# A change to a kernel

A Trainium2 kernel in raw Bass for eight cores. Each change is traced through the code before it is run; then its result is given, and at the end why.

## The inputs

From the reference program:

~~~python
kernel_name = 'mk_adaln_d1_jaxref_r4_1b4b87'
~~~

The reference program's inputs, by name, type and shape, before any split over the cores:

~~~text
L0_attn_x: float32 [8, 512, 512]
L0_attn_Wk: float32 [512, 512]
L0_attn_Wv: float32 [512, 512]
L0_attn_Wr: float32 [512, 512]
L0_attn_Wo: float32 [512, 512]
L0_attn_time_decay: float32 [16, 32]
L0_attn_time_first: float32 [16, 32]
L0_ffn_w_gate_up: float32 [4096, 512]
L0_ffn_w_proj: float32 [512, 2048]
L0_c: float32 [8, 512]
L0_wmod: float32 [512, 3072]
~~~

## The kernel

This version passes the check below. Parts that the changes do not touch are left out, as marked.

~~~python
import math
from contextlib import ExitStack
import concourse.bass as bass
from concourse import mybir
F32 = mybir.dt.float32
F32R = mybir.dt.float32r
BF16 = mybir.dt.bfloat16
ALU = mybir.AluOpType
ACT = mybir.ActivationFunctionType
CORES = 8
P = 128
T = 512
D = 512
HID = 2048
KD = D // P
TT = T // P
HALF = T // 2
GROUP = 64
NJ = HID // P
BLOCK = 1024
PIECE = 512
N_MOD = 6 * KD
RING_MOD = 4
RING_RAW = 3
RING_GU = 6
RING_Q = 8
RING_SCALE = 4
RING_HID = 3
LN_EPS = 1e-5
DEN_EPS = 1e-6
W_MIN, W_MAX = math.exp(-10.0), math.exp(10.0)
RMS_EPS = 2.0 ** -23
SCALE_MIN = 1.0011717677116394e-08
SA = tuple(2 * k for k in range(KD))
CA = tuple(2 * k + 1 for k in range(KD))
GA, SB, CB, GB = (tuple(range(2 * KD + n * KD, 3 * KD + n * KD)) for n in range(4))
BLOCKS = [("gu", 0), ("gu", 1)]
for i in range(NJ // 2 - 1):
    BLOCKS += [("gu", 2 * i + 2), ("proj", i), ("gu", 2 * i + 3)]
BLOCKS += [("proj", NJ // 2 - 1)]
POSITION = {blk: q for q, blk in enumerate(BLOCKS)}
N_BLOCKS = len(BLOCKS)
ATTN_BLOCKS = 5
LAST_BY_DMA = NJ - 4
PLACED = (0, 1, N_BLOCKS - 1)
PIECES = 3
SINGLE = 3
N_PAIRS = (N_BLOCKS - SINGLE - 1) // 2
LAST_UNIT = SINGLE + N_PAIRS
STEPS_BEFORE = 2 * (ATTN_BLOCKS + 1) + 1
GB_BESIDE = {4: GB[:2], 5: GB[2:]}
GATE_BESIDE = 10
POOL_OUT = (1,)
VECTOR_OUT = (0, 2, 3)
KVR_PARTS = [(c, ws) for c in (0, 1) for ws in (slice(0, 1), slice(1, 3))] + [(c, slice(0, 3)) for c in range(2, KD)]
T1_BANKS = (0, 1, 2, 7)
KVR_BANKS = ((3, 4, 5), (0, 1, 2))
Y_BANKS = (4, 5, 3, 6)
BCAST_BANK = 6
MEAN_BANK = 7
T2_BANKS = ((0, 1), (2, 3))
UP_BANKS = (4, 5, 6)
HOLD_BANKS = (6, 2)
C_BANK = 6
WARM_UP, WARM_UP_AGAIN = 70, 12
def attn_ffn_block(nc, x, c_row, wmod_t, w_kvr, w_o, blocks, decay_in, first_in, out):
    x_v = x.rearrange("(t p) d -> t p d", p=P)
    out_v = out.rearrange("(t p) d -> t p d", p=P)
    wmod_v = wmod_t.rearrange("(i n) p d -> i p n d", n=2)
    with ExitStack() as ctx:
        def sem(name):
            return ctx.enter_context(nc.semaphore(name))
        def keep(name, shape, dt, stack=ctx):
            return stack.enter_context(nc.sbuf_tensor(name, shape, dt))
        bank = [ctx.enter_context(nc.psum_tensor(f"bank{n}", [P, PIECE], F32)) for n in range(8)]
        with ExitStack() as early:
            kvr_hi = keep("kvr_hi", [P, KD, 3, KD, P], F32R, early)
            kvr_raw = keep("kvr_raw", [P, KD, 3, KD, P], F32, early)
        with ExitStack() as early:
            keep("kvr_hi_again", [P, KD, 3, KD, P], F32, early)
            kvr_lo = keep("kvr_lo", [P, KD, 3, KD, P], F32R, early)
        wq_proj = keep("wq_proj", [P, NJ // 2, 2, PIECE], F32R)
        h2 = keep("h2", [P, 2, KD, T], F32R)
        with ExitStack() as early:
            hf = keep("hf", [P, KD, T], F32, early)
        q_sign_first = keep("q_sign_first", [P, 4, BLOCK], BF16)
        with ExitStack() as early:
            wo_raw = keep("wo_raw", [P, KD, D], F32, early)
        q_sign_last = keep("q_sign_last", [P, 2, BLOCK], BF16)
        q_abs_last = keep("q_abs_last", [P, 2, BLOCK], BF16)
        with ExitStack() as early:
            keep("h_first", [P, 2, KD, T], F32, early)
            xn1 = keep("xn1", [P, TT, D], F32, early)
        with ExitStack() as early:
            keep("h_and_rw", [P, 16 * T], F32, early)
            kw = keep("kw", [P, 2, T], F32, early)
            er = keep("er", [P, 2, T], F32, early)
            den = keep("den", [P, 2, T], F32, early)
            num = keep("num", [P, 2, T], F32, early)
        with ExitStack() as early:
            h = keep("h", [P, 2, KD, T], F32R, early)
            rw = keep("rw", [P, KD, T], F32, early)
            keep("rw_again", [P, KD, T], F32, early)
        xn2 = keep("xn2", [P, TT, D], F32)
        h2f = keep("h2f", [P, KD, HALF], F32)
        sg = keep("sg", [P, 2, T], F32)
        hid_s = keep("hid_s", [P, RING_HID, 2, T], F32R)
        hid = keep("hid", [P, 2, T], F32)
        hid_sq = keep("hid_sq", [P, 2, T], F32)
        ssq = keep("ssq", [P, T], F32)
        gb_rows = keep("gb_rows", [P, D], F32)
        wq_gu = keep("wq_gu", [P, RING_GU, KD, 2, P], F32R)
        wmod_sb = keep("wmod_sb", [P, RING_MOD, 2, D], F32)
        xs = keep("xs", [P, TT, D], F32)
        wv = keep("wv", [P, T], F32)
        with ExitStack() as early:
            c_one = keep("c_one", [1, D], F32, early)
        raw = keep("raw", [P, RING_RAW, BLOCK], F32)
        q_abs = keep("q_abs", [P, RING_Q - 2, BLOCK], BF16)
        q_sign = keep("q_sign", [P, 2, BLOCK], BF16)
        q_scale = keep("q_scale", [P, RING_SCALE, BLOCK], BF16)
        q_mask = keep("q_mask", [P, 2, BLOCK], BF16)
        c_silu = keep("c_silu", [P, D], F32)
        ga_rows = keep("ga_rows", [P, D], F32)
        ident = keep("ident", [P, P], F32)
        ones = keep("ones", [P, P], F32)
        diag = keep("diag", [P, KD, P], F32)
        group_mean = keep("group_mean", [P, P], BF16)
        mod = keep("mod", [P, N_MOD], F32)
        sign = keep("sign", [P, 2, KD], F32)
        minus_half = keep("minus_half", [P, TT], F32)
        silu_table = keep("silu_table", [P, 1], F32)
        decay = keep("decay", [P, KD], F32)
        first = keep("first", [P, KD], F32)
        ln_st = keep("ln_st", [P, 2 * TT, 6], F32)
        ln_mv = keep("ln_mv", [P, 2 * TT, 2], F32)
# ... lines 137 to 154 left out
        c_ready = sem("c_ready")
        decay1 = sem("decay1")
        decay_ready = sem("decay_ready")
        mod_done = sem("mod_done")
        gate_step = sem("gate_step")
        diag_ready = sem("diag_ready")
        bcast_filled = sem("bcast_filled")
        bcast_read = sem("bcast_read")
        ln_stats = sem("ln_stats")
        ln_step = sem("ln_step")
        ln_var = sem("ln_var")
        ln_rstd = sem("ln_rstd")
        xn_ready = sem("xn_ready")
        t1_filled = sem("t1_filled")
        t2_filled = sem("t2_filled")
        hf_ready = sem("hf_ready")
        h_hi_ready = sem("h_hi_ready")
        h_lo_ready = sem("h_lo_ready")
        h2f_ready = sem("h2f_ready")
        shift_ready = sem("shift_ready")
        xn2_ready = sem("xn2_ready")
        h2_hi_ready = sem("h2_hi_ready")
        h2_lo_ready = sem("h2_lo_ready")
        kvr_hi_ready = sem("kvr_hi_ready")
        kvr_lo_ready = sem("kvr_lo_ready")
        kvr_filled = sem("kvr_filled")
        exp_ready = sem("exp_ready")
        er_ready = sem("er_ready")
        clip_done = sem("clip_done")
        first_done = sem("first_done")
        den_done = sem("den_done")
        er1_ready = sem("er1_ready")
        wv_ready = sem("wv_ready")
        num_done = sem("num_done")
        prod_done = sem("prod_done")
        rec_done = sem("rec_done")
        rwf_ready = sem("rwf_ready")
        wo_scaled = sem("wo_scaled")
        y_filled = sem("y_filled")
        x2_ready = sem("x2_ready")
        abs_ready = sem("abs_ready")
        sign_ready = sem("sign_ready")
        mean_filled = sem("mean_filled")
        mean_read = sem("mean_read")
        scale_ready = sem("scale_ready")
        rest_ready = sem("rest_ready")
        mask_ready = sem("mask_ready")
        value_ready = sem("value_ready")
        masked = sem("masked")
        signed_ready = sem("signed_ready")
        placed = sem("placed")
        wq_landed = [sem(f"wq_landed{i}") for i in range(RING_Q)]
        up_filled = sem("up_filled")
        silu_ready = sem("silu_ready")
        hid_ready = sem("hid_ready")
        hi_ready = sem("hi_ready")
        lo_ready = sem("lo_ready")
        sq_ready = sem("sq_ready")
        sq_added = [sem(f"sq_added{i}") for i in range(2)]
        down_done = sem("down_done")
        sq_joined = sem("sq_joined")
        ssq_filled = sem("ssq_filled")
        ms_ready = sem("ms_ready")
        inv_ready = sem("inv_ready")
        out_filled = sem("out_filled")
        out_scaled = sem("out_scaled")
        vector_out_ready = sem("vector_out_ready")
        pool_out_ready = sem("pool_out_ready")
        def gu_place(j):
            return (j + 2) % RING_GU
        def wait_wq(engine, q):
            if q in PLACED:
                engine.wait_ge(placed, PLACED.index(q) + 1)
            else:
                rounds = len([b for b in range(q % RING_Q, q + 1, RING_Q) if b not in PLACED])
                engine.wait_ge(wq_landed[q % RING_Q], rounds * 16)
        def quantized_place(engine, q):
            kind, n = BLOCKS[q]
            if kind == "gu":
                if n >= RING_GU:
                    engine.wait_ge(up_filled, 2 * (n - RING_GU) + 2)
                return wq_gu[:, gu_place(n)].rearrange("p k g n -> p (k g n)")
            engine.wait_ge(kvr_filled, 3 * KD)
            return wq_proj[:, n].rearrange("p a n -> p (a n)")
        def beside(j, first, count):
            return range(min(first + PIECES * j, count), min(first + PIECES * (j + 1), count))
        def pieces_beside(j):
            return beside(j, 2 * ATTN_BLOCKS, 2 * N_BLOCKS)
        def unit_of(q):
            return q if q < SINGLE else min(SINGLE + (q - SINGLE) // 2, LAST_UNIT)
        def abs_block(q):
            place = (q + 1) % RING_Q
            return q_abs[:, place] if place < RING_Q - 2 else q_abs_last[:, place - RING_Q + 2]
        def sign_block(q):
            place = (q + 1) % RING_Q
            if place < 4:
                return q_sign_first[:, place]
            return q_sign[:, place - 4] if place < 6 else q_sign_last[:, place - 6]
        def unit_range(n, ring):
            if n < SINGLE:
                return n + 1, n + 2
            if n == LAST_UNIT:
                return N_BLOCKS % ring, N_BLOCKS % ring + 1
            first = (SINGLE + 2 * (n - SINGLE) + 1) % ring
            return first, first + 2
        def abs_unit(n):
            lo, hi = unit_range(n, RING_Q)
            rows = q_abs[:, lo:hi] if lo < RING_Q - 2 else q_abs_last[:, lo - RING_Q + 2:hi - RING_Q + 2]
            return rows.rearrange("p a n -> p (a n)")
        def sign_unit(n):
            lo, hi = unit_range(n, RING_Q)
            if lo < 4:
                rows = q_sign_first[:, lo:hi]
            elif lo < 6:
                rows = q_sign[:, lo - 4:hi - 4]
            else:
                rows = q_sign_last[:, lo - 6:hi - 6]
            return rows.rearrange("p a n -> p (a n)")
        def scale_unit(n):
            lo, hi = unit_range(n, RING_SCALE)
            return q_scale[:, lo:hi].rearrange("p a n -> p (a n)")
        def mask_unit(n):
            return q_mask[:, 0:(2 if SINGLE <= n < LAST_UNIT else 1)].rearrange("p a n -> p (a n)")
        def parts_beside(j):
            return range(9 * j // 4 + 1, min(9 * (j + 1) // 4, 3 * N_PAIRS) + 1)
        def columns_2_bank(n, k):
            return bank[T2_BANKS[n][k // 2]][:, (k % 2) * HALF:(k % 2 + 1) * HALF]
        def sq_sum(j):
            return (ssq, wv)[j % 2][:]
        def half_of(rows, k, n):
            return rows[:, k, n * HALF:(n + 1) * HALF]
        block = ctx.enter_context(nc.Block())
        @block.sync
        def _(sp):
            def load_wmod(i):
                if i >= RING_MOD:
                    sp.wait_ge(mod_done, 2 * (i - RING_MOD) + 2)
                sp.dma_start(wmod_sb[:, i % RING_MOD], wmod_v[i]).then_inc(wmod_in[i % RING_MOD], 16)
            def load_kvr(n):
                c, ws = KVR_PARTS[n]
                sp.dma_start(kvr_raw[:, c, ws], w_kvr[c][:, ws]).then_inc(kvr_in[n], 16)
            def load_raw(q):
                if q >= RING_RAW:
                    sp.wait_ge(sign_ready, q - RING_RAW + 1)
                sp.dma_start(raw[:, q % RING_RAW], blocks[q]).then_inc(raw_in[q % RING_RAW], 16)
            sp.dma_start(c_one[:], c_row).then_inc(c_in, 16)
            for t in range(TT):
                sp.dma_start(xs[:, t], x_v[t]).then_inc(x_in[t], 16)
            load_wmod(0)
            load_kvr(0)
            load_wmod(1)
            load_kvr(1)
            load_wmod(2)
            load_wmod(3)
            sp.dma_start(decay[:], decay_in).then_inc(cols_in, 16)
            sp.dma_start(first[:], first_in).then_inc(cols_in, 16)
            load_kvr(2)
            load_kvr(3)
            load_kvr(4)
            sp.wait_ge(c_filled, 1)
            load_raw(0)
            load_wmod(4)
            load_wmod(5)
            load_kvr(5)
            load_raw(1)
            load_wmod(6)
            load_wmod(7)
            sp.dma_start(wo_raw[:], w_o).then_inc(wo_in, 16)
            load_raw(2)
            load_wmod(8)
            load_wmod(9)
            for q in range(3, N_BLOCKS):
                load_raw(q)
                if q == ATTN_BLOCKS + 2:
                    load_wmod(10)
                    load_wmod(11)
            for n, t in enumerate(VECTOR_OUT):
                sp.wait_ge(vector_out_ready, n + 1)
                sp.dma_start(out_v[t], xs[:, t]).then_inc(out_out, 16)
                if n == 0:
                    sp.wait_ge(pool_out_ready, 1)
                    sp.dma_start(out_v[POOL_OUT[0]], xs[:, POOL_OUT[0]]).then_inc(out_out, 16)
            sp.wait_ge(out_out, TT * 16)
        @block.tensor
        def _(pe):
            def mean_of_groups(q, piece):
                pe.wait_ge(abs_ready, q + 1)
                if 2 * q + piece > 0:
                    pe.wait_ge(mean_read, 2 * q + piece)
                if (q, piece) == divmod(pieces_beside(GATE_BESIDE).start, 2):
                    pe.wait_ge(bcast_read, 2)
                nc.tensor.matmul(bank[MEAN_BANK][:], group_mean[:], abs_block(q)[:, piece * PIECE:(piece + 1) * PIECE],
                                 start=True, stop=True).then_inc(mean_filled, 1)
            def broadcast_gate(n, into):
                pe.wait_ge(diag_ready, (n + 1) * KD)
                for k in range(KD):
                    mm = nc.tensor.matmul(bank[into][:, k * P:(k + 1) * P], ones[:], diag[:, k, :],
                                          start=True, stop=True)
                mm.then_inc(bcast_filled, 1)
            def kvr_part(c, w):
                return [n for n, (cn, ws) in enumerate(KVR_PARTS) if cn == c and ws.start <= w < ws.stop][0]
            def first_product(k, w):
                if k == 0 and w < 2:
                    pe.wait_ge(kvr_in[w], 16)
                mm = nc.tensor.matmul(bank[KVR_BANKS[0][w]][:], kvr_raw[:, 0, w, k, :], hf[:, k, :],
                                      start=k == 0, stop=k == KD - 1)
                if k == KD - 1:
                    mm.then_inc(kvr_filled, 1)
            def first_kvr_tiles():
                for k in (0, 1):
                    pe.wait_ge(hf_ready, k + 1)
                    first_product(k, 0)
                    first_product(k, 1)
                for k in (2, 3):
                    pe.wait_ge(hf_ready, k + 1)
                    first_product(k, 0)
                first_product(2, 1)
                first_product(3, 1)
                for k in range(KD):
                    first_product(k, 2)
            def kvr_tile(c, w):
                into = bank[KVR_BANKS[c % 2][w]]
                products = ((0, 0), (0, 1), (1, 0))
                for hp, wp in products:
                    if hp == 0 and w == KVR_PARTS[kvr_part(c, w)][1].start:
                        if wp:
                            pe.wait_ge(kvr_lo_ready, kvr_part(c, w) - 1)
                        else:
                            pe.wait_ge(kvr_hi_ready, kvr_part(c, w) - 1)
                    for k in range(KD):
# ... lines 385 to 390 left out
            def project(t, c):
                mm = nc.tensor.matmul(bank[Y_BANKS[t]][:], rw[:, c, t * P:(t + 1) * P], wo_raw[:, c, :],
                                      start=c == 0, stop=c == KD - 1)
                if c == KD - 1:
                    mm.then_inc(y_filled, 1)
            def rows_2(n):
                for t in (0, 1):
                    pe.wait_ge(xn2_ready, 2 * n + t + 1)
                    for k in range(KD):
                        into = bank[T2_BANKS[n][k // 2]]
                        col = (k % 2) * HALF + t * P
                        mm = nc.tensor.transpose(into[:, col:col + P], xn2[:, 2 * n + t, k * P:(k + 1) * P], ident[:])
                        if t == 1:
                            mm.then_inc(t2_filled, 1)
            def up_tile(n, amid=()):
                j, g = divmod(n, 2)
                wait_wq(pe, POSITION["gu", j])
                if n >= 3:
                    pe.wait_ge(hid_ready if (n - 3) % 2 else silu_ready, (n - 3) // 2 + 1)
                for part in range(2):
                    for k in range(KD):
                        mm = nc.tensor.matmul(bank[UP_BANKS[n % 3]][:], wq_gu[:, gu_place(j), k, g, :], h2[:, part, k, :],
                                              start=(part == 0 and k == 0), stop=(part == 1 and k == KD - 1))
                    if part == 0:
                        for q, piece in amid:
                            mean_of_groups(q, piece)
                mm.then_inc(up_filled, 1)
            def first_tiles(half, part):
                tokens = slice(half * HALF, (half + 1) * HALF)
                for k in range(KD):
                    pe.wait_ge((h2_hi_ready, h2_lo_ready)[part], half * KD + k + 1)
                    if half == 0 and part == 0 and k == 0:
                        wait_wq(pe, POSITION["gu", 0])
                    for g in range(2):
                        mm = nc.tensor.matmul(bank[UP_BANKS[g]][:, tokens], wq_gu[:, gu_place(0), k, g, :],
                                              h2[:, part, k, tokens], start=(part == 0 and k == 0),
                                              stop=(part == 1 and k == KD - 1))
                        if half == 1 and part == 1 and k == KD - 1:
                            mm.then_inc(up_filled, 1)
            def down_tile(j, t):
                for part in range(2):
                    mm = nc.tensor.matmul(bank[t][:], hid_s[:, j % RING_HID, part, t * P:(t + 1) * P],
                                          wq_proj[:, j // 2, j % 2, :],
                                          start=(j == 0 and part == 0), stop=(j == NJ - 1 and part == 1))
                return mm
            def wait_down(j):
                wait_wq(pe, POSITION["proj", j // 2])
                pe.wait_ge(lo_ready, j + 1)
            def sum_tokens(squares):
                for s in range(TT):
                    mm = nc.tensor.matmul(bank[MEAN_BANK][:, s:s + 1], squares[:, s * P:(s + 1) * P], ones[:, 0:1],
                                          start=s == 0, stop=s == TT - 1)
                return mm
            def hold_clock(count, into):
                for _ in range(count):
                    nc.tensor.matmul(bank[into][:, 0:P], group_mean[:], group_mean[:], start=True, stop=True)
            pe.wait_ge(consts, 5)
            pe.wait_ge(silu_c, 1)
            nc.tensor.matmul(bank[C_BANK][:], ones[0:1, :], c_one[:], start=True, stop=True).then_inc(c_filled, 1)
            hold_clock(WARM_UP, HOLD_BANKS[1])
            for t in range(TT):
                pe.wait_ge(xn_ready, t + 1)
                for k in range(KD):
                    mm = nc.tensor.transpose(bank[T1_BANKS[k]][:, t * P:(t + 1) * P], xn1[:, t, k * P:(k + 1) * P], ident[:])
                    if t == TT - 1:
                        mm.then_inc(t1_filled, 1)
            hold_clock(WARM_UP_AGAIN, KVR_BANKS[0][0])
            first_kvr_tiles()
            for c in range(1, KD):
                for w in range(3):
                    if c >= 2:
                        pe.wait_ge((exp_ready, er_ready, wv_ready)[w], c - 1)
                    kvr_tile(c, w)
                    if (c, w) == (1, 2):
                        mean_of_groups(0, 0)
                    if (c, w) == (2, 0):
                        mean_of_groups(0, 1)
                        broadcast_gate(0, BCAST_BANK)
                    if c == 2 and w > 0:
                        mean_of_groups(1, w - 1)
            pe.wait_ge(exp_ready, KD - 1)
            pe.wait_ge(er_ready, KD - 1)
            pe.wait_ge(wv_ready, KD - 1)
            pe.wait_ge(bcast_read, 1)
            for c in range(KD):
                pe.wait_ge(wo_scaled, c + 1)
                pe.wait_ge(rwf_ready, c + 1)
                for t in range(TT):
                    project(t, c)
                if c == 1:
                    mean_of_groups(2, 0)
                if c == 2:
                    mean_of_groups(2, 1)
            mean_of_groups(3, 0)
            rows_2(0)
            mean_of_groups(3, 1)
            pe.wait_ge(x2_ready, 2)
            first_tiles(0, 0)
            first_tiles(0, 1)
            rows_2(1)
            mean_of_groups(4, 0)
            first_tiles(1, 0)
            first_tiles(1, 1)
            mean_of_groups(4, 1)
            for j in range(NJ):
                pieces = [divmod(p, 2) for p in pieces_beside(j)]
                sooner = 1 if j == 1 else 0
                if j > 0:
                    up_tile(2 * j, pieces[:sooner])
                if j == GATE_BESIDE:
                    pe.wait_ge(mean_read, pieces_beside(j).start)
                    broadcast_gate(1, MEAN_BANK)
                    sooner = -1
                for q, piece in pieces[sooner:sooner + 1] if sooner >= 0 else ():
                    mean_of_groups(q, piece)
                if j > 0:
                    up_tile(2 * j + 1)
                for q, piece in pieces[0:1] if sooner < 0 else pieces[sooner + 1:2]:
                    mean_of_groups(q, piece)
                if j >= 2:
                    wait_down(j - 2)
                    for t in range(TT):
                        mm = down_tile(j - 2, t)
                        if t == 1:
                            for q, piece in pieces[sooner + 2:sooner + 3] if sooner < 0 else pieces[2:3]:
                                mean_of_groups(q, piece)
                    mm.then_inc(down_done, 1)
                    for q, piece in pieces[2:3] if sooner < 0 else ():
                        mean_of_groups(q, piece)
                else:
                    for q, piece in pieces[2:3]:
                        mean_of_groups(q, piece)
            wait_down(NJ - 2)
            for t in range(TT):
                down_tile(NJ - 2, t)
            pe.wait_ge(bcast_read, 2)
            pe.wait_ge(sq_joined, NJ - LAST_BY_DMA)
            sum_tokens(ssq[:]).then_inc(ssq_filled, 1)
            wait_down(NJ - 1)
            for t in range(TT):
                down_tile(NJ - 1, t).then_inc(out_filled, 1)
        @block.scalar
        def _(act):
            def magnitude(q):
                act.wait_ge(raw_in[q % RING_RAW], (q // RING_RAW + 1) * 16)
                if q >= RING_Q:
                    wait_wq(act, q - RING_Q)
                if (q + 1) % RING_Q == RING_Q - 2:
                    act.wait_ge(y_filled, TT)
                nc.scalar.activation(abs_block(q), raw[:, q % RING_RAW], ACT.Abs).then_inc(abs_ready, 1)
            def sign_of(q):
                if q == 0:
                    act.wait_ge(kvr_filled, 3)
                    act.wait_ge(h_lo_ready, KD)
                nc.scalar.activation(sign_block(q), raw[:, q % RING_RAW], ACT.Sign).then_inc(sign_ready, 1)
            def abs_and_sign(q):
                magnitude(q)
                sign_of(q)
            def take_mean(q, piece):
                act.wait_ge(mean_filled, 2 * q + piece + 1)
                if q >= RING_SCALE and piece == 0:
                    act.wait_ge(value_ready, unit_of(q - RING_SCALE) + 1)
                nc.scalar.activation(q_scale[:, (q + 1) % RING_SCALE, piece * PIECE:(piece + 1) * PIECE],
                                     bank[MEAN_BANK][:], ACT.Copy).then_inc(mean_read, 1)
            def split_hi(n):
                c, ws = KVR_PARTS[n]
                act.wait_ge(kvr_in[n], 16)
                nc.scalar.activation(kvr_hi[:, c, ws], kvr_raw[:, c, ws], ACT.Copy).then_inc(kvr_hi_ready, 1)
            def take_gate(n, rows, into):
                act.wait_ge(bcast_filled, n + 1)
                nc.scalar.activation(rows[:], bank[into][:], ACT.Copy).then_inc(bcast_read, 1)
            act.wait_ge(consts, 5)
            act.wait_ge(c_in, 16)
            nc.scalar.activation(c_one[:], c_one[:], ACT.Silu).then_inc(silu_c, 1)
            act.wait_ge(c_filled, 1)
            nc.scalar.activation(c_silu[:], bank[C_BANK][:], ACT.Copy).then_inc(c_ready, 1)
            nc.scalar.activation(silu_table[:], minus_half[:, 0:1], ACT.Exp)
            def columns(k):
                act.wait_ge(t1_filled, k + 1)
                act.wait_ge(mod_done, 2 * k + 2)
                nc.scalar.activation(hf[:, k, :], bank[T1_BANKS[k]][:], ACT.Identity, scale=mod[:, CA[k]:CA[k] + 1],
                                     bias=mod[:, SA[k]:SA[k] + 1]).then_inc(hf_ready, 1)
            def columns_hi(k):
                act.wait_ge(hf_ready, k + 1)
                nc.scalar.activation(h[:, 0, k, :], hf[:, k, :], ACT.Copy).then_inc(h_hi_ready, 1)
            columns(0)
            columns_hi(0)
            columns(1)
            columns_hi(1)
            columns(2)
            columns_hi(2)
            columns(3)
            columns_hi(3)
            split_hi(2)
            split_hi(3)
            act.wait_ge(cols_in, 32)
            nc.scalar.activation(decay[:], decay[:], ACT.Exp).then_inc(decay1, 1)
            nc.scalar.activation(first[:], first[:], ACT.Exp).then_inc(decay_ready, 1)
            act.wait_ge(decay1, 1)
            nc.scalar.activation(decay[:], decay[:], ACT.Exp, scale=-1.0).then_inc(decay_ready, 1)
            def exp_k(c):
                act.wait_ge(kvr_filled, 3 * c + 1)
                if c >= 2:
                    act.wait_ge(wv_ready, c - 1)
                nc.scalar.activation(kw[:, c % 2, :], bank[KVR_BANKS[c % 2][0]][:], ACT.Exp).then_inc(exp_ready, 1)
            def exp_r(c):
                act.wait_ge(kvr_filled, 3 * c + 2)
                if c >= 2:
                    act.wait_ge(prod_done, c - 1)
                e = er[:, c % 2, :]
                nc.scalar.activation(e, bank[KVR_BANKS[c % 2][1]][:], ACT.Exp, scale=-1.0).then_inc(er_ready, 1)
                act.wait_ge(er_ready, c + 1)
                nc.scalar.activation(e, e, ACT.Copy, bias=1.0).then_inc(er1_ready, 1)
            def diagonals(n, cols):
                act.wait_ge(gate_step, 4 * n + 4)
                if n > 0:
                    act.wait_ge(bcast_filled, n)
                for k in range(KD):
                    nc.scalar.activation(diag[:, k, :], ident[:], ACT.Copy,
                                         scale=mod[:, cols[k]:cols[k] + 1]).then_inc(diag_ready, 1)
            exp_k(0)
            exp_r(0)
            split_hi(4)
            exp_k(1)
            exp_r(1)
            abs_and_sign(0)
            split_hi(5)
            take_mean(0, 0)
            diagonals(0, GA)
            exp_k(2)
            take_mean(0, 1)
            take_gate(0, ga_rows, BCAST_BANK)
            abs_and_sign(1)
            exp_r(2)
            take_mean(1, 0)
            take_mean(1, 1)
            abs_and_sign(2)
            exp_k(3)
            exp_r(3)
            abs_and_sign(3)
            take_mean(2, 0)
            abs_and_sign(4)
            take_mean(2, 1)
            nc.scalar.activation(silu_table[:], decay[:, 0:1], ACT.Silu)
            def columns_2(n, k, out, done):
                act.wait_ge(t2_filled, n * KD + 2 * (k // 2) + 2)
                act.wait_ge(mod_done, CB[k] + 1)
                nc.scalar.activation(out, columns_2_bank(n, k), ACT.Identity, scale=mod[:, CB[k]:CB[k] + 1],
                                     bias=mod[:, SB[k]:SB[k] + 1]).then_inc(done, 1)
            def normalize_half(n):
                act.wait_ge(shift_ready, n + 1)
                for t in (2 * n, 2 * n + 1):
                    nc.scalar.activation(xn2[:, t, :], xs[:, t], ACT.Identity, scale=rstd[:, TT + t:TT + t + 1],
                                         bias=shift[:, t:t + 1]).then_inc(xn2_ready, 1)
            for n in range(2):
                normalize_half(n)
                if n == 0:
                    take_mean(3, 0)
                else:
                    abs_and_sign(5)
                for k in range(KD):
                    columns_2(n, k, half_of(h2[:, 0], k, n), h2_hi_ready)
                for k in range(KD):
                    if n > 0:
                        act.wait_ge(h2_lo_ready, k + 1)
                    columns_2(n, k, h2f[:, k, :], h2f_ready)
                if n == 0:
                    take_mean(3, 1)
            take_mean(4, 0)
            def split_hid(j):
                act.wait_ge(hid_ready, j + 1)
                if j >= RING_HID:
                    act.wait_ge(down_done, j - RING_HID + 1)
                nc.scalar.activation(hid_s[:, j % RING_HID, 0, :], hid[:, j % 2, :], ACT.Copy).then_inc(hi_ready, 1)
            def square(j):
                if j == 1:
                    act.wait_ge(num_done, KD)
                if 4 <= j < LAST_BY_DMA + 3:
                    act.wait_ge(sq_added[j % 2], (j // 2 - 1) * 16)
                if j >= LAST_BY_DMA + 3:
                    act.wait_ge(sq_joined, j - LAST_BY_DMA - 1)
                nc.scalar.activation(sq_sum(j) if j < 2 else hid_sq[:, j % 2, :], hid[:, j % 2, :],
                                     ACT.Square).then_inc(sq_ready, 1)
            def weight_step(u):
                (sign_of if u % 2 else magnitude)(u // 2)
            for j in range(NJ):
                pieces = [divmod(p, 2) for p in pieces_beside(j)]
                steps = list(beside(j, STEPS_BEFORE, 2 * N_BLOCKS))
                if j == 1:
                    take_mean(*pieces[0])
                act.wait_ge(up_filled, 2 * j + 1)
                if j >= 2:
                    act.wait_ge(hid_ready, j - 1)
                nc.scalar.activation(sg[:, j % 2, :], bank[UP_BANKS[2 * j % 3]][:], ACT.Silu).then_inc(silu_ready, 1)
                if j == 0:
                    take_mean(4, 1)
                    magnitude(6)
                if j == GATE_BESIDE:
                    take_gate(1, gb_rows, MEAN_BANK)
                for q, piece in pieces[0:1] if j != 1 else ():
                    take_mean(q, piece)
                for u in steps[0:1]:
                    weight_step(u)
                for q, piece in pieces[1:2]:
                    take_mean(q, piece)
                if j == GATE_BESIDE - 1:
                    diagonals(1, GB)
                if j > 0:
                    split_hid(j - 1)
                if j > 0:
                    square(j - 1)
                for q, piece in pieces[2:3]:
                    take_mean(q, piece)
                for u in steps[1:3]:
                    weight_step(u)
            split_hid(NJ - 1)
            square(NJ - 1)
        @block.vector
        def _(dve):
            nc.vector.memset(minus_half[:], -0.5).then_inc(consts, 1)
            nc.vector.memset(ones[:], 1.0).then_inc(consts, 1)
            nc.vector.memset(group_mean[:], 0.0).then_inc(mean_zero, 1)
            dve.wait_ge(mean_zero, 1)
            nc.vector.memset(group_mean[0:GROUP, 0:GROUP], 1.0 / GROUP).then_inc(consts, 1)
            nc.vector.memset(group_mean[GROUP:P, GROUP:P], 1.0 / GROUP).then_inc(consts, 1)
            def row_stats(s, rows):
                nc.vector.bn_stats(ln_st[:, s, :], rows).then_inc(ln_stats, 1)
            def variance(lo, hi):
                dve.wait_ge(ln_stats, hi)
                for s in range(lo, hi):
                    nc.vector.bn_aggr(ln_mv[:, s, :], ln_st[:, s, :]).then_inc(ln_step, 1)
                dve.wait_ge(ln_step, hi)
                nc.vector.tensor_scalar(ln_ve[:, lo:hi], ln_mv[:, lo:hi, 1], LN_EPS, None, ALU.add).then_inc(ln_var, 1)
            def normalize(s, dst, rows):
                nc.vector.tensor_scalar(dst, rows, ln_mv[:, s, 0:1], rstd[:, s:s + 1],
                                        ALU.subtract, ALU.mult).then_inc(xn_ready, 1)
            def modulation(n, start=0.0):
                dve.wait_ge(wmod_in[n // 2 % RING_MOD], (n // 2 // RING_MOD + 1) * 16)
                w = wmod_sb[:, n // 2 % RING_MOD, n % 2, :]
                nc.vector.tensor_tensor_reduce(w, w, c_silu[:], 1.0, start, ALU.mult, ALU.add,
                                               mod[:, n:n + 1]).then_inc(mod_done, 1)
            def clamp(n, cols):
                gate, s = mod[:, cols[0]:cols[-1] + 1], sign[:, n, :]
                nc.vector.tensor_scalar(s, gate, 0.0, 2.0, ALU.is_ge, ALU.mult).then_inc(gate_step, 1)
                dve.wait_ge(gate_step, 4 * n + 1)
                nc.vector.tensor_scalar(s, s, -1.0, None, ALU.add).then_inc(gate_step, 1)
                dve.wait_ge(gate_step, 4 * n + 2)
                nc.vector.tensor_tensor(gate, gate, s, ALU.mult).then_inc(gate_step, 1)
                dve.wait_ge(gate_step, 4 * n + 3)
                nc.vector.scalar_tensor_tensor(out=gate, in0=gate, scalar=0.25, in1=s, op0=ALU.max,
                                               op1=ALU.mult).then_inc(gate_step, 1)
            def last_block(n):
                return n if n < SINGLE else min(SINGLE + 2 * (n - SINGLE) + 1, N_BLOCKS - 1)
            def clamp_scale(n):
                dve.wait_ge(mean_read, 2 * last_block(n) + 2)
                nc.vector.tensor_scalar(scale_unit(n), scale_unit(n), SCALE_MIN, None, ALU.max).then_inc(scale_ready, 1)
            def rest(n):
                dve.wait_ge(scale_ready, n + 1)
                nc.vector.tensor_tensor(scale_unit(n), scale_unit(n), abs_unit(n), ALU.subtract).then_inc(rest_ready, 1)
            def edge(n):
                dve.wait_ge(rest_ready, n + 1)
                nc.vector.tensor_tensor(mask_unit(n), scale_unit(n), abs_unit(n), ALU.is_lt).then_inc(mask_ready, 1)
            def value(n):
                dve.wait_ge(rest_ready, n + 1)
                nc.vector.tensor_tensor(abs_unit(n), abs_unit(n), scale_unit(n), ALU.add).then_inc(value_ready, 1)
            def mask(n):
                dve.wait_ge(mask_ready, n + 1)
                dve.wait_ge(value_ready, n + 1)
                nc.vector.tensor_tensor(abs_unit(n), abs_unit(n), mask_unit(n), ALU.mult).then_inc(masked, 1)
            def signed(n):
                dve.wait_ge(masked, n + 1)
                dve.wait_ge(sign_ready, last_block(n) + 1)
                nc.vector.tensor_tensor(abs_unit(n), abs_unit(n), sign_unit(n), ALU.mult).then_inc(signed_ready, 1)
            def signed_in_place(n):
                dst = quantized_place(dve, last_block(n))
                dve.wait_ge(masked, n + 1)
                dve.wait_ge(sign_ready, last_block(n) + 1)
                nc.vector.tensor_tensor(dst, abs_unit(n), sign_unit(n), ALU.mult).then_inc(placed, 1)
            def quantize_part(u):
                pair, third = divmod(u, 3)
                n = SINGLE + pair
                if third == 0:
                    mask(n - 1)
                    signed(n - 1)
                elif third == 1:
                    clamp_scale(n)
                    rest(n)
                else:
                    edge(n)
                    value(n)
            for n in range(2):
                for t in (2 * n, 2 * n + 1):
                    dve.wait_ge(x_in[t], 16)
                    row_stats(t, xs[:, t])
                variance(2 * n, 2 * n + 2)
            for n in range(2):
                dve.wait_ge(ln_rstd, n + 1)
                for t in (2 * n, 2 * n + 1):
                    normalize(t, xn1[:, t, :], xs[:, t, :])
# ... lines 790 to 803 left out
            def weights_and_den(c):
                k_w = kw[:, c % 2, :]
                dve.wait_ge(exp_ready, c + 1)
                nc.vector.tensor_scalar(k_w, k_w, W_MIN, W_MAX, ALU.max, ALU.min).then_inc(clip_done, 1)
                dve.wait_ge(clip_done, c + 1)
                nc.vector.tensor_tensor(k_w[:, 0:1], k_w[:, 0:1], first[:, c:c + 1], ALU.mult).then_inc(first_done, 1)
                dve.wait_ge(first_done, c + 1)
                if c >= 2:
                    dve.wait_ge(rwf_ready, c - 1)
                nc.vector.tensor_tensor_scan(den[:, c % 2, :], decay[:, c:c + 1].to_broadcast([P, T]), k_w, 0.0,
                                             ALU.mult, ALU.add).then_inc(den_done, 1)
            def numerator(c):
                dve.wait_ge(kvr_filled, 3 * c + 3)
                nc.vector.tensor_tensor(wv[:], bank[KVR_BANKS[c % 2][2]][:], kw[:, c % 2, :], ALU.mult).then_inc(wv_ready, 1)
                dve.wait_ge(wv_ready, c + 1)
                nc.vector.tensor_tensor_scan(num[:, c % 2, :], decay[:, c:c + 1].to_broadcast([P, T]), wv[:], 0.0,
                                             ALU.mult, ALU.add).then_inc(num_done, 1)
            def denominator(c):
                d = den[:, c % 2, :]
                dve.wait_ge(er1_ready, c + 1)
                dve.wait_ge(den_done, c + 1)
                nc.vector.scalar_tensor_tensor(out=d, in0=d, scalar=DEN_EPS, in1=er[:, c % 2, :], op0=ALU.add,
                                               op1=ALU.mult).then_inc(prod_done, 1)
                dve.wait_ge(prod_done, c + 1)
                nc.vector.reciprocal(d, d).then_inc(rec_done, 1)
            def quotient(c):
                dve.wait_ge(rec_done, c + 1)
                dve.wait_ge(num_done, c + 1)
                nc.vector.tensor_tensor(rw[:, c, :], num[:, c % 2, :], den[:, c % 2, :], ALU.mult).then_inc(rwf_ready, 1)
            for c in range(KD):
# ... lines 834 to 839 left out
                if c == 0:
                    denominator(c)
                    numerator(c)
                else:
                    numerator(c)
                    denominator(c)
# ... lines 846 to 855 left out
            def residual(t):
                dve.wait_ge(y_filled, t + 1)
                nc.vector.tensor_tensor(xs[:, t], bank[Y_BANKS[t]][:], xs[:, t], ALU.add).then_inc(x2_ready, 1)
            def stats_2(t):
                dve.wait_ge(x2_ready, t + 1)
                row_stats(TT + t, xs[:, t])
            def row_shift(n):
                dve.wait_ge(ln_rstd, 3 + n)
                rows = slice(TT + 2 * n, TT + 2 * n + 2)
                nc.vector.scalar_tensor_tensor(out=shift[:, 2 * n:2 * n + 2], in0=ln_mv[:, rows, 0], scalar=-1.0,
                                               in1=rstd[:, rows], op0=ALU.mult, op1=ALU.mult).then_inc(shift_ready, 1)
            def split_h2_lo(n):
                for k in range(KD):
                    dve.wait_ge(h2_hi_ready, n * KD + k + 1)
                    dve.wait_ge(h2f_ready, n * KD + k + 1)
                    nc.vector.tensor_tensor(half_of(h2[:, 1], k, n), h2f[:, k, :], half_of(h2[:, 0], k, n).bitcast(F32),
                                            ALU.subtract).then_inc(h2_lo_ready, 1)
# ... lines 873 to 905 left out
            def split_hid_lo(j):
                dve.wait_ge(hi_ready, j + 1)
                nc.vector.tensor_tensor(hid_s[:, j % RING_HID, 1, :], hid[:, j % 2, :],
                                        hid_s[:, j % RING_HID, 0, :].bitcast(F32), ALU.subtract).then_inc(lo_ready, 1)
            def join_sums():
                for i in range(2):
                    dve.wait_ge(sq_added[i], (LAST_BY_DMA - i) // 2 * 16)
                nc.vector.tensor_tensor(ssq[:], ssq[:], wv[:], ALU.add).then_inc(sq_joined, 1)
            def join_square(j):
                dve.wait_ge(sq_ready, j + 1)
                dve.wait_ge(sq_joined, j - LAST_BY_DMA)
                nc.vector.tensor_tensor(ssq[:], ssq[:], hid_sq[:, j % 2, :], ALU.add).then_inc(sq_joined, 1)
# ... lines 918 to 953 left out
            def scale_out(t):
                dve.wait_ge(out_filled, t + 1)
                nc.vector.scalar_tensor_tensor(out=xn2[:, t, :], in0=bank[t][:], scalar=inv[:, t:t + 1], in1=gb_rows[:],
                                               op0=ALU.mult, op1=ALU.mult).then_inc(out_scaled, 1)
            def add_residual(t):
                dve.wait_ge(out_scaled, t + 1)
                nc.vector.tensor_tensor(xs[:, t], xn2[:, t, :], xs[:, t], ALU.add).then_inc(vector_out_ready, 1)
# ... lines 961 to 978 left out
            def root(call, lo, hi):
                pool.wait_ge(ln_var, call + 1)
                nc.gpsimd.tensor_tensor(rstd[:, lo:hi], ln_ve[:, lo:hi], minus_half[:, 0:hi - lo],
                                        ALU.pow).then_inc(ln_rstd, 1)
            def split_lo(n):
                c, ws = KVR_PARTS[n]
                pool.wait_ge(kvr_hi_ready, n - 1)
                nc.gpsimd.tensor_tensor(kvr_lo[:, c, ws], kvr_raw[:, c, ws], kvr_hi[:, c, ws].bitcast(F32),
                                        ALU.subtract).then_inc(kvr_lo_ready, 1)
            def widen(q):
                dst = quantized_place(pool, q)
                pool.wait_ge(signed_ready, unit_of(q) - 1)
                nc.gpsimd.dma_start(dst, abs_block(q)).then_inc(wq_landed[q % RING_Q], 16)
# ... lines 992 to 1005 left out
            def add_squares(j):
                pool.wait_ge(sq_ready, j + 1)
                if j >= 4:
                    pool.wait_ge(sq_added[j % 2], (j // 2 - 1) * 16)
                nc.gpsimd.dma_start(sq_sum(j), hid_sq[:, j % 2, :], accum_op=ALU.add).then_inc(sq_added[j % 2], 16)
# ... lines 1011 to 1023 left out
def kernel(L0_attn_x, L0_attn_Wk, L0_attn_Wv, L0_attn_Wr, L0_attn_Wo, L0_attn_time_decay, L0_attn_time_first,
# ... lines 1025 to 1035 left out
    shared = {
        "wmod_t": np.stack([wmod[m, k] for m, k in order]),
        "w_kvr": kvr.transpose(1, 4, 0, 3, 2),
        "w_o": np.asarray(L0_attn_Wo).T.reshape(KD, P, D).transpose(1, 0, 2),
        "blocks": np.stack([gate_up[n] if kind == "gu" else proj[n] for kind, n in BLOCKS]),
        "decay_in": np.asarray(L0_attn_time_decay).reshape(KD, P).T,
        "first_in": np.asarray(L0_attn_time_first).reshape(KD, P).T,
# ... lines 1043 to 1047 left out
    args = [nc.dram_tensor(n, a.shape, mybir.dt.from_np(a.dtype), kind="ExternalInput").ap()
            for n, a in per_core[0].items()]
    out = nc.dram_tensor("out", (T, D), F32, kind="ExternalOutput").ap()
    attn_ffn_block(nc, *args, out)
    r = run_bass_kernel_spmd(nc, per_core, core_ids=list(range(CORES)))
    return np.stack([r.results[b]["out"] for b in range(CORES)])
~~~

## The check

Each version is built for the chip and then run in the instruction-level simulator with its race detector on. The run must end, and the outputs must be finite and agree with the reference within bounds. A version can fail by a data race, a semaphore race, a deadlock, NaN or inf, wrong values, a read of memory that it has not written, or a refusal by the build. The simulator fills memory that was never written with NaN and refuses most reads of bytes that still belong to an earlier tile.

## Change 1, to the kernel above

~~~diff
--- before.py
+++ after.py
@@ -44,6 +44,7 @@
 LAST_BY_DMA = NJ - 4
 PLACED = (0, 1, N_BLOCKS - 1)
 PIECES = 3
+MORE = 4
 SINGLE = 3
 N_PAIRS = (N_BLOCKS - SINGLE - 1) // 2
 LAST_UNIT = SINGLE + N_PAIRS
@@ -237,9 +238,12 @@
             engine.wait_ge(kvr_filled, 3 * KD)
             return wq_proj[:, n].rearrange("p a n -> p (a n)")
         def beside(j, first, count):
-            return range(min(first + PIECES * j, count), min(first + PIECES * (j + 1), count))
+            return range(min(first + PIECES * max(j - 1, 0), count), min(first + PIECES * j, count))
         def pieces_beside(j):
-            return beside(j, 2 * ATTN_BLOCKS, 2 * N_BLOCKS)
+            more = range(min(max(j - 1, 0), MORE), min(j, MORE))
+            all_before = 2 * ATTN_BLOCKS
+            return range(min(all_before + PIECES * max(j - 1, 0) + more.start, 2 * N_BLOCKS),
+                         min(all_before + PIECES * j + more.stop, 2 * N_BLOCKS))
         def unit_of(q):
             return q if q < SINGLE else min(SINGLE + (q - SINGLE) // 2, LAST_UNIT)
         def abs_block(q):
@@ -276,7 +280,7 @@
         def mask_unit(n):
             return q_mask[:, 0:(2 if SINGLE <= n < LAST_UNIT else 1)].rearrange("p a n -> p (a n)")
         def parts_beside(j):
-            return range(9 * j // 4 + 1, min(9 * (j + 1) // 4, 3 * N_PAIRS) + 1)
+            return range(9 * j // 4 + (2 if j == 1 else 1), min(9 * (j + 1) // 4, 3 * N_PAIRS) + (2 if j == 0 else 1))
         def columns_2_bank(n, k):
             return bank[T2_BANKS[n][k // 2]][:, (k % 2) * HALF:(k % 2 + 1) * HALF]
         def sq_sum(j):
@@ -494,7 +498,7 @@
             mean_of_groups(4, 1)
             for j in range(NJ):
                 pieces = [divmod(p, 2) for p in pieces_beside(j)]
-                sooner = 1 if j == 1 else 0
+                sooner = 1 if j < 2 else 0
                 if j > 0:
                     up_tile(2 * j, pieces[:sooner])
                 if j == GATE_BESIDE:
@@ -520,6 +524,8 @@
                 else:
                     for q, piece in pieces[2:3]:
                         mean_of_groups(q, piece)
+                for q, piece in pieces[3:4]:
+                    mean_of_groups(q, piece)
             wait_down(NJ - 2)
             for t in range(TT):
                 down_tile(NJ - 2, t)
@@ -687,7 +693,7 @@
                     magnitude(6)
                 if j == GATE_BESIDE:
                     take_gate(1, gb_rows, MEAN_BANK)
-                for q, piece in pieces[0:1] if j != 1 else ():
+                for q, piece in pieces[0:1] if j > 1 else ():
                     take_mean(q, piece)
                 for u in steps[0:1]:
                     weight_step(u)
@@ -701,7 +707,11 @@
                     square(j - 1)
                 for q, piece in pieces[2:3]:
                     take_mean(q, piece)
-                for u in steps[1:3]:
+                for u in steps[1:2]:
+                    weight_step(u)
+                for q, piece in pieces[3:4]:
+                    take_mean(q, piece)
+                for u in steps[2:3]:
                     weight_step(u)
             split_hid(NJ - 1)
             square(NJ - 1)
~~~

### Trace

1. The diff, hunk by hunk.
 - `MORE = 4`: new constant.
 - `beside`: trip j now yields the old trip j-1's range; trip 0 yields an empty one. Its remaining user is `steps` in the scalar stream.
 - `pieces_beside`: the same delay, plus one extra piece for each of trips 1 to 4.
 - `parts_beside`: the boundary between j=0 and j=1 moves by one part (vector stream).
 - Tensor loop: `sooner = 1 if j < 2`; a fourth piece at the end of a trip.
 - Scalar loop: piece 0 is taken at its usual place only if j > 1; a fourth `take_mean` sits between `steps[1]` and `steps[2]`.
 Touched: bank 7 (`MEAN_BANK`), `abs_ready`, `mean_filled`, `mean_read`, `q_scale`, the raw ring, and the vector quantizing order.

2. Constants. NJ = 16. BLOCKS = 2 + 7·3 + 1 = 24, so N_BLOCKS = 24 and there are 48 pieces. N_PAIRS = (24-3-1)//2 = 10, LAST_UNIT = 13. STEPS_BEFORE = 13. Unit 3 covers blocks 3,4; unit 4 blocks 5,6; unit n blocks 2n-3 and 2n-2; unit 13 is block 23.

3. Pieces by trip: j=0: range(10,10), empty. j=1: start 10+0+0, stop 10+3+1 = 14, so 10..13. j=2: start 10+3+1 = 14, stop 18. j=3: 18..21. j=4: 22..25. j=5: more=range(4,4), 26..28. j=6: 29..31. j=7: 32..34. j=8: 35..37. j=9: 38..40. j=10: 41..43. j=11: 44..46. j=12: 47. No piece is skipped or repeated.

4. Steps by trip: u from 13. j=0: empty. j=1: 13,14,15. j=2: 16,17,18. j=3: 19..21. j=4: 22..24. j=5: 25..27. Trip j starts at 13+3(j-1). u=13 is sign(6), 14 is magnitude(7), 15 is sign(7). The last, 47, falls in j=12 (46,47). `magnitude(6)` still runs in j=0 and `abs_and_sign(5)` before, so the sequence is whole.

5. Can a mean need an abs that the scalar engine issues only after a take that needs the mean? Trip 1: pieces (5,0),(5,1),(6,0),(6,1). Scalar order: take(5,0), Silu(1), sign(6), take(5,1), split_hid(0), square(0), take(6,0), mag(7), take(6,1), sign(7). Blocks 5 and 6 have their abs by then.
 Trip 2: pieces (7,0),(7,1),(8,0),(8,1); steps 16 mag(8), 17 sign(8), 18 mag(9). Order: take(7,0), mag(8), take(7,1), take(8,0), sign(8), take(8,1), mag(9). Abs 7 and 8 precede their takes.
 Trip 3: (9,0),(9,1),(10,0),(10,1); steps 19 sign(9), 20 mag(10), 21 sign(10). Order: take(9,0), sign(9), take(9,1), split, square, take(10,0), then mag(10). The take of (10,0) waits `mean_filled` 21; its matmul waits `abs_ready` 11, which is mag(10).

6. Is this really a circle? `for q, piece in pieces[2:3]: take_mean(q, piece)` stands before `for u in steps[1:2]: weight_step(u)`. In trip 3 steps are `beside(3,13,48)` = range(13+6, 13+9) = 19,20,21; steps[0] is 19, odd, so `sign_of(9)`; steps[1] is 20, `magnitude(10)`. pieces_beside(3): more = range(min(2,4), min(3,4)) = range(2,3); start 10+3·2+2 = 18, stop 10+9+3 = 22. pieces[2] = 20 = (10,0).
 `abs_ready` at that point: magnitudes 0..4, 5, 6 (j=0), 7 (j=1, step 14), 8 (step 16), 9 (step 18). Ten increments, so the value is 10.
 The tensor engine's `mean_of_groups(10, 0)` does `pe.wait_ge(abs_ready, q + 1)`, that is 11. The scalar engine does `act.wait_ge(mean_filled, 2 * q + piece + 1)`, that is 21. `mean_filled` stands at 20 after pieces 0..19.

7. Could another source lift either count? Only `magnitude` increments `abs_ready`, and it lives in the scalar stream, which runs in program order. Only `mean_of_groups` increments `mean_filled`; `broadcast_gate` uses `bcast_filled` and `hold_clock` increments nothing. The tensor stream issues means in order 18,19,20 in trip 3: `up_tile(6, pieces[:0])`, pieces[0:1], up_tile(7), pieces[1:2], then pieces[2:3] after down tile t == 1. It blocks on `abs_ready` >= 11. Neither side can advance.

8. The unchanged arithmetic, as a check on this reading. Before, trip j had pieces 10+3j.. and steps 13+3j... At old j=2, pieces 16,17,18 with steps 19,20,21: pieces[2]=(9,0), needing mag(9)=u 18, done earlier. Piece p needs step 2·(p//2); for pieces[2] = 12+3j this is at most 12+3j, below the first step 13+3j. So the old order was always clear. With the extras, pieces[2] in trip j is 10+3(j-1)+(j-1)+2 = 12+3(j-1)+(j-1), against 13+3(j-1) as the first step. At j=3 it is 20, against a first step of 19: step 20 itself is required and is steps[1]. The lead of two extra pieces has used up the margin.

9. Is trip 3 reached? Trip 1 on the tensor side: sooner=1, `up_tile(2, pieces[:1])` issues (5,0) amid, then pieces[1:2], up_tile(3), pieces[2:2] is empty since sooner+1 = 2, then the else branch issues pieces[2:3], then pieces[3:4]. The order 10,11,12,13 holds. The scalar `take_mean(*pieces[0])` at j=1 precedes Silu, matching the mean amid tile 2. Trip 0 has no pieces and `pieces[0]` is not indexed there. Mean (5,0) needs `mean_read` 10, met by `take_mean(4,1)` in j=0.

10. Does the raw ring or the quantizer stop it sooner? mag(8) needs raw block 8 in slot 2, loaded after `sign_ready` 6, met by sign(5). For q >= RING_Q, mag(8) waits `wait_wq(act, 0)`, `placed` >= 1. mag(9) waits `placed` 2. `take_mean(8,0)` waits `value_ready` >= unit_of(4)+1 = 4. The vector loop and pool body that call these are left out, so their timing is not claimed; any blocking there would also be a stop, not a different class.
 `parts_beside`: j=0 gives range(1, 4), that is parts 1..3; j=1 gives range(9//4+2 = 4, 18//4+1 = 5), that is part 4; j=2 starts at 5. The parts stay contiguous. Part 1 needs `mean_read` 2·last_block(3)+2 = 10, met by the take of (4,1). Part 4 needs `mean_read` 14, met in trip 1.

11. Other places: at j=10 the `bcast_read` guard uses `pieces_beside(10).start` = 41 = (20,1), and the tensor side's `mean_read` wait of 41 is met by earlier takes. The guard follows the new start. No new buffer appears, so space is unaffected.

12. Weighing. Data accesses to bank 7 stay ordered by `mean_read` and `mean_filled`, so neither a bank conflict nor stale data comes first. The certain fault is trip 3: the scalar engine waits for mean 21 while that mean waits for the eleventh abs, issued later on the same in-order scalar queue. This holds on every schedule. Forecast: the run stops in a deadlock.

Verdict before the run: it deadlocks (chance of passing: 3 in 100).

### Result

The version deadlocked.

~~~text
DeadlockException: Deadlock detected!
simulate(): machine quiescent with 5 timeline(s) still parked — deadlock:
  Core 0: ACT waits for PE, PE waits for ACT.
  Core 0: ACT is stuck at I-1351 (EventSemaphore, just before kernel.py:559): mean_filled (Sem168) is 20 and must be >= 21. PE I-635 (Matmult, kernel.py:350) would add 1, but comes 1 instruction after I-634, where PE is stuck; 27 more instructions would add to it.
  Core 0: PE is stuck at I-634 (EventSemaphore, just before kernel.py:350): abs_ready (Sem166) is 10 and must be >= 11. ACT I-1355 (Activation, kernel.py:546) would add 1, but comes 3 instructions after I-1351, where ACT is stuck; 13 more instructions would add to it.
  Core 0: PL is stuck at I-2211 (DMACopy, kernel.py:1020): sq_ready (Sem190) is 3 and must be >= 4. ACT I-1373 (Activation, kernel.py:678) would add 1, but comes 15 instructions after I-1351, where ACT is stuck; 12 more instructions would add to it.
  Core 0: SP is stuck at I-111 (DMACopy, kernel.py:303): sign_ready (Sem167) is 10 and must be >= 11. ACT I-1358 (Activation, kernel.py:551) would add 1, but comes 5 instructions after I-1351, where ACT is stuck; 13 more instructions would add to it.
  Core 0: DVE is stuck at I-1916 (EventSemaphore, just before kernel.py:939): up_filled (Sem185) is 8 and must be >= 10. PE I-652 (Matmult, kernel.py:416) would add 1, but comes 16 instructions after I-634, where PE is stuck; 23 more instructions would add to it.
~~~

## Trying a fix

Steps 5 to 8 found it: ACT at `mean_filled` 20 of 21, PE at `abs_ready` 10 of 11. The delayed `beside` holds `magnitude(10)` back. A repair must restore the three-step lead in every trip; reordering trip 3 alone leaves take (11,0) ahead of `magnitude(11)` in trip 4. `MORE` must equal the three pieces lost.

~~~diff
--- before.py
+++ after.py
@@ -45,5 +45,5 @@
 PLACED = (0, 1, N_BLOCKS - 1)
 PIECES = 3
-MORE = 4
+MORE = 3
 SINGLE = 3
 N_PAIRS = (N_BLOCKS - SINGLE - 1) // 2
@@ -239,5 +239,5 @@
             return wq_proj[:, n].rearrange("p a n -> p (a n)")
         def beside(j, first, count):
-            return range(min(first + PIECES * max(j - 1, 0), count), min(first + PIECES * j, count))
+            return range(min(first + PIECES * j, count), min(first + PIECES * (j + 1), count))
         def pieces_beside(j):
             more = range(min(max(j - 1, 0), MORE), min(j, MORE))
~~~

Steps start at 13+3j again. Pieces run 10..13, 14..17 and 18..21 in trips 1 to 3, then start at 10+3j, so every magnitude precedes its take. Trip 0 stays without means and the fourth slots remain. The main risk is part 4, which now needs `mean_read` 14 from the last take of trip 1, and part 3 in trip 0; the left-out vector and Pool loops could hide a circle there, but the failing run passed both. Chance of passing: 88 in 100.

The patched version passed the check.

The run confirms that the patched order completes; it was not run on a chip. It cures the fault. "`MORE` must equal the three pieces lost" and "must restore the three-step lead" are false: with `beside` restored and `MORE = 4`, `pieces[2]` is at most `steps[0]`, which is issued first, so each magnitude still precedes its take. The restored `beside` removes the circle, since step 20 returns to trip 2. The `MORE` hunk, untested alone, gives up trip 4's fourth piece; the steps' delay goes too. "Trip 0 stays without means" misses `take_mean(4, 1)`. "Passed both" rests on left-out loops.

## Why change 1 failed

The rule is that a wait cannot be met if the increments it needs depend, directly or through another engine, on a later instruction of the engine that holds it. Before the change, each trip's steps began past its last piece, so every magnitude preceded its take. The Trainium skill's hang page names unsatisfiable semaphore waits as a cause of kernel hangs, and its PSUM page calls ScalarE's queue strict FIFO, so a chip would likely hang too (not run).

The trace in hindsight. The forecast of a deadlock was right. Steps 6 and 7 decided it and hold. Step 7's tensor order also agrees with the message: `up_filled` stands at 8, two from `first_tiles` and six from tiles 2 to 7, before the mean of piece 20. Step 10 left timing to unprinted vector and Pool code; the result settles that doubt up to trip 3, since the scalar engine passed those waits and stopped only at I-1351. The patched version ran to the end, so no second fault stood behind the first in the order it uses; that says nothing of `MORE = 4` in the later trips.

To carry over. When a change shifts one of two interleaved schedules by a trip, or lets one gain on the other, list for each trip which producing step each consumer needs, and check that on an in-order queue the step is issued before the wait; test the trip where the extra items have used up the lead.
